# A change to a kernel

A Trainium2 kernel in raw Bass for eight cores. Each change is traced through the code before it is run; then its result is given, and at the end why.

## The inputs

From the reference program:

~~~python
kernel_name = 'mk_seq_postln_d1_jaxref_1024_c0ec82'
~~~

The reference program's inputs, by name, type and shape, before any split over the cores:

~~~text
L0_attn_resid: float32 [8, 4096, 1024]
L0_attn_W_Q: float32 [1024, 16, 64]
L0_attn_W_K: float32 [1024, 8, 64]
L0_attn_W_V: float32 [1024, 8, 64]
L0_attn_W_out: float32 [64, 16, 1024]
L0_attn_b_out: float32 [1024]
L0_ffn_wqkv: float32 [2, 1024, 1536]
L0_ffn_q_scale: float32 [2, 64]
L0_ffn_k_scale: float32 [2, 64]
L0_ffn_wo: float32 [2, 512, 1024]
L0_ffn_ln_g: float32 [2, 1024]
L0_ffn_ln_b: float32 [2, 1024]
L0_ffn_w1: float32 [2, 1024, 5460]
L0_ffn_b1: float32 [2, 5460]
L0_ffn_w2: float32 [2, 2730, 1024]
L0_ffn_b2: float32 [2, 1024]
~~~

## The kernel

This version passes the check below. Parts that the changes do not touch are left out, as marked.

~~~python
import numpy as np
import ml_dtypes
from contextlib import ExitStack
import concourse.bass as bass
import concourse.mybir as mybir
from concourse.bass_utils import run_bass_kernel_spmd
F32 = mybir.dt.float32
BF16 = mybir.dt.bfloat16
AF = mybir.ActivationFunctionType
ALU = mybir.AluOpType
T = 4096
D = 1024
NC = 8
QB = 512
NQB = T // QB
EPS = 1e-5
XW = 4160
XO = 64
NJ = 22
JW = [128] * 21 + [42]
HID = 2730
DEBUG = False
class Count:
    def __init__(self, sem):
        self.sem = sem
        self.val = 0
def p1_step_parts(b, s):
    if s < 4 * b:
        return [(s, 0, 512, 0, None)]
    if s == 4 * b:
        return [(4 * b, 0, 512, 0, 0)]
    if s == 4 * b + 1:
        return [(4 * b + 1, 128, 384, 128, 128), (4 * b + 3, 384, 128, 0, 0)]
    return [(4 * b + 2, 256, 256, 256, 256)]
def p1_first_col(b, s):
    return 256 if s == 4 * b + 2 else 0
def p1_plan():
    steps, start = [], []
    for b in range(NQB):
        start.append(len(steps))
        for p in range(8):
            for s in range(4 * b + 3):
                steps.append((b, p, s))
    start.append(len(steps))
    parts = {}
    def put(it, unit, c0=0, c1=NC):
        parts.setdefault(it, []).append((unit, c0, c1))
    def spread(its, group):
        pieces = []
        for u in group:
            n = 1 if u[0] in ("AT", "CT") else NC
            pieces += [(u, c) for c in range(n)]
        for i, (u, c) in enumerate(pieces):
            it = its[(i * len(its)) // len(pieces)]
            if u[0] in ("AT", "CT"):
                put(it, u)
            elif it in parts and parts[it][-1][0] == u and parts[it][-1][2] == c:
                parts[it][-1] = (u, parts[it][-1][1], c + 1)
            else:
                put(it, u, c, c + 1)
    for b in range(NQB):
        nxt, bef = b + 1 < NQB, b >= 1
        n = 4 * b + 3
        K = [("K", b + 1, i) for i in range(4)] if nxt else []
        V = [("V", b + 1, i) for i in range(4)] if nxt else []
        AT = [("AT", b + 1, i) for i in range(4)] if nxt else []
        W = [("W", b - 1, i) for i in range(8)] if bef else []
        CT = [("CT", b - 1, i) for i in range(4)] if bef else []
        groups = [AT[0:2] + V[0:2] + AT[2:4], W[0:2], W[2:4] + CT[0:1], W[4:6] + CT[1:2],
                  W[6:8] + CT[2:3], K[0:2] + CT[3:4], K[2:4], V[2:4]]
        for p in range(8):
            i0 = start[b] + p * n + 2
            if b == 0 and p == 0:
                for i in range(2, 8):
                    put(i // 2 - 1, ("Q", 0, i))
            if p == 0 and bef:
                put(i0, ("Q", b, 7))
            elif p >= 1 and nxt:
                put(i0, ("Q", b + 1, p - 1))
            spread(range(i0 + 1, i0 + n) if n > 3 else range(i0, i0 + n), groups[p])
    for i in range(8):
        put(start[NQB] + 6 + i // 2, ("W", NQB - 1, i))
    for i in range(4):
        put(start[NQB] + 14 + i, ("CT", NQB - 1, i))
    return steps, start, parts
def p1_outer_attention(nc, dr, ident_bf, mk):
    ctx = ExitStack()
    en = ctx.enter_context
    sems = []
    def sem(n):
        sems.append(nc.alloc_semaphore(name="p1_" + n))
        return sems[-1]
    wq_s = en(nc.sbuf_tensor("a_wq", [128, NC, D], BF16))
    wk_s = en(nc.sbuf_tensor("a_wk", [128, NC, 512], BF16))
    wv_s = en(nc.sbuf_tensor("a_wv", [128, NC, 512], BF16))
    wo_s = en(nc.sbuf_tensor("a_wo", [128, NC, D], BF16))
    bo_s = en(nc.sbuf_tensor("a_bo", [128, D], F32))
    kt = en(nc.sbuf_tensor("a_kt", [128, 4, T], BF16))
    vt = en(nc.sbuf_tensor("a_vt", [128, T // 128, 4, 192], BF16))
    qt = en(nc.sbuf_tensor("a_qt", [128, 8, 512], BF16))
    xT = en(nc.sbuf_tensor("a_xT", [128, NC, 512], BF16))
    xin = en(nc.sbuf_tensor("a_xin", [128, 2, D], BF16))
    pt = en(nc.sbuf_tensor("a_pt", [128, 4, 2, 512], BF16))
    zc = en(nc.sbuf_tensor("a_zc", [128, 2, 512], F32))
    rd = en(nc.sbuf_tensor("a_rd", [128, 512], F32))
    zt = en(nc.sbuf_tensor("a_zt", [128, 2, 8, 512], BF16))
    y = en(nc.sbuf_tensor("a_y", [128, 4, D], F32))
    yb = en(nc.sbuf_tensor("a_yb", [128, 2, D], BF16))
    xs = en(nc.sbuf_tensor("a_xs", [128, NC, 256], BF16))
    st = en(nc.sbuf_tensor("a_st", [128, 4, 12], F32))
    mv = en(nc.sbuf_tensor("a_mv", [128, 4, 4], F32))
    ps_s = [en(nc.psum_tensor(f"a_pss{i}", [128, 2, 512], F32)) for i in range(2)]
    ps_z = [en(nc.psum_tensor(f"a_psz{i}", [128, 512], F32)) for i in range(2)]
    ps_f = [en(nc.psum_tensor(f"a_psf{i}", [128, 512], F32)) for i in range(2)]
    w_in = [sem(f"w_in{i}") for i in range(5)]
    bo_in = sem("bo_in")
    x_in = [sem(f"x_in{i}") for i in range(2)]
    xr_in = [sem(f"xr_in{i}") for i in range(4)]
    x1_out = [sem(f"x1_out{i}") for i in range(4)]
    xt_out = sem("xt_out")
    ones_set = sem("ones_set")
    res_set = sem("res_set")
    s_done = sem("s_done")
    e_done = sem("e_done")
    pv_done = sem("pv_done")
    z_copied = sem("z_copied")
    den_ln = sem("den_ln")
    den_inv = sem("den_inv")
    zt_done = sem("zt_done")
    f_done = sem("f_done")
    f_free = sem("f_free")
    y_var = sem("y_var")
    y_ln = sem("y_ln")
    y_rstd = sem("y_rstd")
    y_norm = sem("y_norm")
    yb_set = sem("yb_set")
    v_own = sem("v_own")
    steps, start, parts = p1_plan()
    NG = len(steps)
    last_it = max(max(parts), NG + 4)
    n_st = lambda b: 4 * b + 3
    pair_last = [start[b] + (p + 1) * n_st(b) - 1 for b in range(NQB) for p in range(8)]
    pv_at = {}
    for g, (b, p, s) in enumerate(steps):
        pv_at.setdefault(g + (3 if s == 0 else 2), []).append(g)
    first_units = ([("AT", 0, i) for i in range(4)] + [("K", 0, i) for i in range(4)]
                   + [("Q", 0, i) for i in range(2)] + [("V", 0, i) for i in range(4)])
    units = {it: [u for u, _c0, c1 in parts[it] if c1 == NC] for it in sorted(parts)}
    order = first_units + [u for it in sorted(units) for u in units[it]]
    unit_no = {u: i for i, u in enumerate(order)}
    w_tile_it = {}
    for it in units:
        for kind, b, i in units[it]:
            if kind == "W" and i % 2 == 1:
                w_tile_it[b, i // 2] = it
    def unit_done(kind, b, i):
        return unit_no[kind, b, i] + 1
    with nc.Block() as blk:
        @blk.gpsimd
        def _(g):
            def load_x(tile):
                if tile >= 2:
                    g.wait_ge(f_done, unit_done("AT", (tile - 2) // 4, (tile - 2) % 4))
                g.dma_start(xin[:, tile % 2, :], dr["resid"][tile * 128:(tile + 1) * 128, :]
                            ).then_inc(x_in[tile % 2], 16)
            def add_bias(b, i):
                g.wait_ge(xr_in[i], 16 * (b + 1))
                g.tensor_tensor(y[:, i, :], y[:, i, :], bo_s[:, :], ALU.add).then_inc(res_set, 1)
            g.memset(vt[:, :, :, 64:128], 1.0).then_inc(ones_set, 1)
            for tile in range(4):
                load_x(tile)
            g.dma_start(wk_s[:, :, :], dr["wk"]).then_inc(w_in[0], 16)
            g.dma_start(wq_s[:, :, 0:256], dr["wq"][:, :, 0:256]).then_inc(w_in[2], 16)
            g.dma_start(wv_s[:, :, :], dr["wv"]).then_inc(w_in[1], 16)
            g.dma_start(wq_s[:, :, 256:512], dr["wq"][:, :, 256:512]).then_inc(w_in[4], 16)
            g.dma_start(wq_s[:, :, 512:D], dr["wq"][:, :, 512:D]).then_inc(w_in[4], 16)
            load_x(4)
            load_x(5)
            for c in range(0, NC, 2):
                g.dma_start(wo_s[:, c:c + 2, :], dr["wo"][:, c:c + 2, :]).then_inc(w_in[3], 16)
            g.wait_ge(bo_in, 16)
            for b in range(NQB + 1):
                for tile in range(4 * b + 6, min(4 * b + 8, 4 * NQB)):
                    load_x(tile)
                if b >= 1:
                    for i in range(4):
                        add_bias(b - 1, i)
                for tile in range(4 * b + 8, min(4 * b + 10, 4 * NQB)):
                    load_x(tile)
        @blk.sync
        def _(sy):
            sy.dma_start(bo_s[:, :], dr["bout"]).then_inc(bo_in, 16)
            for i in range(4):
                sy.dma_start(y[:, i, :], dr["resid"][i * 128:(i + 1) * 128, :]
                             ).then_inc(xr_in[i], 16)
            def store_x1(b, i):
                t0 = (4 * b + i) * 128
                sy.wait_ge(y_norm, 4 * b + i + 1)
                sy.dma_start(dr["x1"][1 + t0:1 + t0 + 128, :], y[:, i, :]).then_inc(x1_out[i], 16)
            def store_xT(b, h):
                t0 = b * 512 + h * 256
                sy.wait_ge(f_free, unit_done("CT", b, 2 * h + 1))
                sy.dma_start(dr["xT1"][:, XO + t0:XO + t0 + 256]
                             .rearrange("(c p) j -> p c j", p=128), xs[:, :, :]
                             ).then_inc(xt_out, 16)
            for b in range(NQB):
                for i in range(3):
                    store_x1(b, i)
                store_xT(b, 0)
                store_x1(b, 3)
                for i in range(4):
                    if b + 1 < NQB:
                        t0 = (4 * (b + 1) + i) * 128
                        sy.wait_ge(x1_out[i], 16 * (b + 1))
                        sy.wait_ge(yb_set, 4 * b + i + 1)
                        sy.dma_start(y[:, i, :], dr["resid"][t0:t0 + 128, :]
                                     ).then_inc(xr_in[i], 16)
                store_xT(b, 1)
            for i in range(4):
                sy.wait_ge(x1_out[i], 16 * NQB)
            sy.wait_ge(xt_out, 32 * NQB)
        @blk.tensor
        def _(t):
            def wait_bank(n):
                if n >= 2:
                    t.wait_ge(f_free, n - 1)
            def unit(kind, b, i, c0=0, c1=NC):
                n = unit_no[kind, b, i]
                out = ps_f[n % 2]
                if c0 == 0:
                    wait_bank(n)
                if kind == "AT":
                    tile = 4 * b + i
                    t.wait_ge(x_in[tile % 2], 16 * (tile // 2 + 1))
                    for c in range(NC):
                        inst = t.transpose(out[:, :].bitcast(BF16)[:, c * 128:(c + 1) * 128],
                                           xin[:, tile % 2, c * 128:(c + 1) * 128],
                                           ident_bf[:, :])
                elif kind == "CT":
                    t.wait_ge(yb_set, 4 * b + i + 1)
                    for c in range(NC):
                        inst = t.transpose(out[:, :].bitcast(BF16)[:, c * 128:(c + 1) * 128],
                                           yb[:, i % 2, c * 128:(c + 1) * 128], ident_bf[:, :])
                elif kind == "K":
                    if c0 == 0:
                        t.wait_ge(w_in[0], 16)
                        t.wait_ge(f_free, unit_done("AT", b, 3))
                    for c in range(c0, c1):
                        inst = t.matmul(out[:, :], wk_s[:, c, i * 128:(i + 1) * 128], xT[:, c, :],
                                        start=(c == 0), stop=(c == NC - 1))
                elif kind == "V":
                    if c0 == 0:
                        t.wait_ge(w_in[1], 16)
                        t.wait_ge(f_free, unit_done("AT", b, i))
                    for c in range(c0, c1):
                        inst = t.matmul(out[:, :], xT[:, c, i * 128:(i + 1) * 128], wv_s[:, c, :],
                                        start=(c == 0), stop=(c == NC - 1))
                elif kind == "Q":
                    if c0 == 0:
                        t.wait_ge(w_in[2], 16)
                        if i >= 2:
                            t.wait_ge(w_in[4], 32)
                        t.wait_ge(f_free, unit_done("AT", b, 3))
                    for c in range(c0, c1):
                        inst = t.matmul(out[:, :], wq_s[:, c, i * 128:(i + 1) * 128], xT[:, c, :],
                                        start=(c == 0), stop=(c == NC - 1))
                else:
                    if c0 == 0:
                        t.wait_ge(w_in[3], 64)
                        t.wait_ge(zt_done, 16 * (b + 1))
                    tile, h = i // 2, i % 2
                    for c in range(c0, c1):
                        inst = t.matmul(out[:, :], zt[:, b % 2, c, tile * 128:(tile + 1) * 128],
                                        wo_s[:, c, h * 512:(h + 1) * 512],
                                        start=(c == 0), stop=(c == NC - 1))
                if c1 == NC:
                    inst.then_inc(f_done, 1)
            def scores(g):
                b, p, s = steps[g]
                if g >= 2:
                    t.wait_ge(e_done, g - 1)
                if s == 0:
                    t.wait_ge(f_free, unit_done("Q", b, p))
                    if p == 0:
                        t.wait_ge(f_free, unit_done("K", b, 3))
                parts = p1_step_parts(b, s)
                masked = [q for q in parts if q[4] is not None]
                for n, (k, q0, w, c0, _m) in enumerate(parts):
                    for h in range(2):
                        inst = t.matmul(ps_s[g % 2][:, h, c0:c0 + w],
                                        kt[h * 64:h * 64 + 64, p // 2, k * 128:(k + 1) * 128],
                                        qt[h * 64:h * 64 + 64, p, q0:q0 + w],
                                        start=(n == 0), stop=not masked, skip_group_check=True)
                for n, (_k, _q, _w, _c, m) in enumerate(masked):
                    for h in range(2):
                        inst = t.matmul(ps_s[g % 2][:, h, m:m + 128], ident_bf[:, :], mk[:, :],
                                        start=False, stop=(n == len(masked) - 1),
                                        skip_group_check=True)
                inst.then_inc(s_done, 1)
            def values(g):
                b, p, s = steps[g]
                pi = 8 * b + p
                t.wait_ge(e_done, g + 1)
                if s == 0:
                    t.wait_ge(ones_set, 1)
                    t.wait_ge(f_free, unit_done("V", b, 3))
                    if pi >= 1:
                        t.wait_ge(z_copied, 2 * pi)
                parts = p1_step_parts(b, s)
                for n, (k, q0, w, c0, _m) in enumerate(parts):
                    for h in range(2):
                        inst = t.matmul(ps_z[h][:, q0:q0 + w],
                                        vt[:, k, p // 2, h * 64:h * 64 + 128],
                                        pt[:, g % 4, h, c0:c0 + w],
                                        start=(s == 0 and n == 0),
                                        stop=(s == n_st(b) - 1), skip_group_check=True)
                inst.then_inc(pv_done, 1)
            for u in first_units:
                unit(*u)
            for it in range(last_it + 1):
                if it < NG:
                    scores(it)
                for u, c0, c1 in parts.get(it, []):
                    unit(*u, c0, c1)
                for g in pv_at.get(it, []):
                    values(g)
        @blk.scalar
        def _(s):
            def den(pi):
                s.wait_ge(z_copied, 2 * (pi + 1))
                if pi >= 1:
                    s.wait_ge(zt_done, 2 * pi)
                s.activation(rd[0:64, :], zc[64:128, 0, :], AF.Ln).then_inc(den_ln, 1)
                s.activation(rd[64:128, :], zc[0:64, 1, :], AF.Ln).then_inc(den_ln, 1)
                s.wait_ge(den_ln, 2 * (pi + 1))
                s.activation(rd[:, :], rd[:, :], AF.Exp, scale=-1.0).then_inc(den_inv, 1)
            def rstd(b, i):
                n = 4 * b + i
                s.wait_ge(y_var, n + 1)
                s.activation(mv[:, i, 2:3], mv[:, i, 2:3], AF.Ln).then_inc(y_ln, 1)
                s.wait_ge(y_ln, n + 1)
                s.activation(mv[:, i, 3:4], mv[:, i, 2:3], AF.Exp, scale=-0.5
                             ).then_inc(y_rstd, 1)
            for it in range(last_it + 4):
                if it < NG:
                    b, p, si = steps[it]
                    lo = p1_first_col(b, si)
                    s.wait_ge(s_done, it + 1)
                    if it >= 4:
                        s.wait_ge(pv_done, it - 3)
                    s.activation(pt[:, it % 4, :, lo:512], ps_s[it % 2][:, :, lo:512], AF.Exp,
                                 scale=0.125).then_inc(e_done, 1)
                for pi in range(8 * NQB):
                    if pair_last[pi] + 3 == it:
                        den(pi)
                for (b, i), at in w_tile_it.items():
                    if at + 1 == it:
                        rstd(b, i)
        @blk.vector
        def _(v):
            own = Count(v_own)
            def unit_out(kind, b, i):
                n = unit_no[kind, b, i]
                src = ps_f[n % 2]
                v.wait_ge(f_done, n + 1)
                if kind == "AT":
                    if i == 0 and b >= 1:
                        v.wait_ge(f_done, unit_done("Q", b - 1, 7))
                    v.tensor_copy(xT[:, :, i * 128:(i + 1) * 128],
                                  src[:, :].bitcast(BF16).rearrange("p (c j) -> p c j", c=NC)
                                  ).then_inc(f_free, 1)
                elif kind == "CT":
                    half = 2 * b + i // 2
                    if i % 2 == 0 and half >= 1:
                        v.wait_ge(xt_out, 16 * half)
                    v.tensor_copy(xs[:, :, (i % 2) * 128:(i % 2) * 128 + 128],
                                  src[:, :].bitcast(BF16).rearrange("p (c j) -> p c j", c=NC)
                                  ).then_inc(f_free, 1)
                elif kind == "K":
                    v.tensor_copy(kt[:, i, b * 512:(b + 1) * 512], src[:, :]).then_inc(f_free, 1)
                elif kind == "V":
                    v.tensor_copy(
                        bass.AP(vt, (4 * b + i) * 768,
                                [[(T // 128) * 768, 128], [192, 4], [128, 2], [1, 64]]),
                        src[:, :].rearrange("p (a e d) -> p a e d", a=4, e=2)
                    ).then_inc(f_free, 1)
                elif kind == "Q":
                    if b >= 1:
                        v.wait_ge(s_done, pair_last[8 * (b - 1) + i] + 1)
                    v.tensor_copy(qt[:, i, :], src[:, :]).then_inc(f_free, 1)
                else:
                    tile, h = i // 2, i % 2
                    v.wait_ge(res_set, 4 * b + tile + 1)
                    v.tensor_tensor(y[:, tile, h * 512:(h + 1) * 512], src[:, :],
                                    y[:, tile, h * 512:(h + 1) * 512], ALU.add
                                    ).then_inc(f_free, 1)
                    v.wait_ge(f_free, n + 1)
                    v.bn_stats(st[:, tile, h * 6:h * 6 + 6], y[:, tile, h * 512:(h + 1) * 512]
                               ).then_inc(v_own, 1)
                    own.val += 1
                    if h == 1:
                        v.wait_ge(v_own, own.val)
                        v.bn_aggr(mv[:, tile, 0:2], st[:, tile, :]).then_inc(v_own, 1)
                        own.val += 1
                        v.wait_ge(v_own, own.val)
                        v.tensor_scalar(mv[:, tile, 2:3], mv[:, tile, 1:2], EPS, None, ALU.add
                                        ).then_inc(y_var, 1)
            def z_copy(pi):
                v.wait_ge(pv_done, pair_last[pi] + 1)
                if pi >= 1:
                    v.wait_ge(zt_done, 2 * pi)
                for h in range(2):
                    v.tensor_copy(zc[:, h, :], ps_z[h][:, :]).then_inc(z_copied, 1)
            def z_scale(pi):
                b, p = pi // 8, pi % 8
                v.wait_ge(den_inv, pi + 1)
                if b >= 2:
                    v.wait_ge(f_done, unit_done("W", b - 2, 7))
                v.tensor_tensor(zt[0:64, b % 2, p, :], zc[0:64, 0, :], rd[0:64, :], ALU.mult
                                ).then_inc(zt_done, 1)
                v.tensor_tensor(zt[64:128, b % 2, p, :], zc[64:128, 1, :], rd[64:128, :], ALU.mult
                                ).then_inc(zt_done, 1)
            def normalize(b, i):
                n = 4 * b + i
                v.wait_ge(y_rstd, n + 1)
                v.tensor_scalar(y[:, i, :], y[:, i, :], mv[:, i, 0:1], mv[:, i, 3:4],
                                ALU.subtract, ALU.mult).then_inc(y_norm, 1)
                v.wait_ge(y_norm, n + 1)
                if n >= 2:
                    v.wait_ge(f_done, unit_done("CT", (n - 2) // 4, (n - 2) % 4))
                v.tensor_copy(yb[:, i % 2, :], y[:, i, :]).then_inc(yb_set, 1)
            for u in first_units:
                unit_out(*u)
            for it in range(last_it + 6):
                for pi in range(8 * NQB):
                    if min(pair_last[pi] + 5, (pair_last + [1 << 30])[pi + 1] + 2) == it:
                        z_scale(pi)
                for u in units.get(it, []):
                    unit_out(*u)
                for pi in range(8 * NQB):
                    if pair_last[pi] + 2 == it:
                        z_copy(pi)
                for (b, i), at in w_tile_it.items():
                    if at + 3 == it:
                        normalize(b, i)
    ctx.close()
    nc.clear_and_free_semaphores(sems)
    nc.all_engine_barrier()
def p2_step_parts(tb, s):
    if tb == 0:
        return [[(4, 0, 512, 0, 0)],
                [(5, 128, 384, 128, 0), (7, 384, 128, 0, 0)],
                [(6, 256, 256, 256, 0)]][s]
    return [[(4, 0, 512, 0, 0)],
            [(3, 0, 512, 384, 1)],
            [(5, 128, 384, 128, 0), (0, 0, 128, 0, 1)],
            [(7, 384, 128, 384, 0), (2, 0, 384, 256, 1)],
            [(6, 256, 256, 256, 0), (1, 0, 256, 128, 1)]][s]
def p2_column(tb, s, n, q0):
    return 0 if tb == 0 and s == 1 and n == 1 else q0
def p2_first_col(tb, s):
    return 256 if tb == 0 and s == 2 else 0
def p2_plan():
    steps, start = [], []
    for tb in range(NQB):
        start.append(len(steps))
        for p in range(4):
            for s in range(5 if tb else 3):
                steps.append((tb, p, s))
    start.append(len(steps))
    units = {}
    def new_block(tb):
        return ([("QK", tb, m) for m in range(8)] + [("V", tb, i) for i in range(4)]
                + [("SS", tb, 0)] + [("IB", tb, m) for m in (0, 4, 1, 5, 2, 6, 3, 7)])
    for tb in range(NQB):
        qk = [("QK", tb + 1, m) for m in range(8)] if tb + 1 < NQB else []
        rest = new_block(tb + 1)[8:] if tb + 1 < NQB else []
        wo = [("W", tb - 1, i) for i in range(8)] if tb else []
        if rest and wo:
            order = (qk + [rest[0], wo[0], rest[1], wo[1], rest[4], rest[2], wo[2], rest[3], wo[3]]
                     + [rest[5], wo[4], rest[6], wo[5], rest[7], wo[6], rest[8], wo[7]] + rest[9:])
        elif rest:
            order = qk + rest[:2] + [rest[4]] + rest[2:4] + rest[5:]
        else:
            order = wo
        weight = {"QK": 8, "V": 8, "SS": 8, "IB": 1, "W": 4}
        total = sum(weight[u[0]] for u in order)
        first = 5 if not rest else 0
        n, run = start[tb + 1] - start[tb] - first, 0
        for u in order:
            units.setdefault(start[tb] + first + (run * n) // total, []).append(u)
            run += weight[u[0]]
    for i in range(8):
        units.setdefault(start[NQB] + 5 + i // 2, []).append(("W", NQB - 1, i))
    return steps, start, units, new_block(0)
def p2_inner_attention(nc, dr, layer, x_in_d, xT_d, x_out_d, ident_bf, mk_i):
    ctx = ExitStack()
    en = ctx.enter_context
    L = str(layer)
    sems = []
    def sem(n):
        sems.append(nc.alloc_semaphore(name=f"p2{L}_{n}"))
        return sems[-1]
    sb = lambda n, shape, dt: en(nc.sbuf_tensor(f"b{L}_{n}", shape, dt))
    w_s = sb("w", [128, NC, 1536], BF16)
    wo_s = sb("wo", [128, 4, D], BF16)
    sc = sb("sc", [128, 4], F32)
    sel = sb("sel", [128, 8, 128], BF16)
    selb = sb("selb", [128, 8, 128], BF16)
    xs = sb("xs", [128, 2, NC, 512], BF16)
    qf = sb("qf", [128, 4, 512], F32)
    t1 = sb("t1", [128, 8, 512], F32)
    sh = sb("sh", [128, 2, 512], F32)
    sq = sb("sq", [128, 8, 512], BF16)
    ssr = sb("ssr", [16, 512], F32)
    inv = sb("inv", [128, 512], BF16)
    tabs = sb("tabs", [128, 2, 4, 512], F32)
    qt = sb("qt", [128, 2, 4, 512], BF16)
    kt = sb("kt", [128, 4, 3, 512], BF16)
    vt = sb("vt", [128, 12, 4, 192], BF16)
    pt = sb("pt", [128, 4, 2, 512], BF16)
    zc = sb("zc", [128, 2, 512], F32)
    rd = sb("rd", [128, 512], F32)
    zt = sb("zt", [128, 2, 4, 512], BF16)
    xr = sb("xr", [128, 4, D], F32)
    ps_s = [en(nc.psum_tensor(f"b{L}_pss{i}", [128, 2, 512], F32)) for i in range(2)]
    ps_z = [en(nc.psum_tensor(f"b{L}_psz{i}", [128, 512], F32)) for i in range(2)]
    ps_f = [en(nc.psum_tensor(f"b{L}_psf{i}", [128, 512], F32)) for i in range(2)]
    wq_in = sem("wq_in")
    wv_in = sem("wv_in")
    wo_in = sem("wo_in")
    con_in = sem("con_in")
    x_in = [sem(f"x_in{i}") for i in range(2)]
    tab_in = [sem(f"tab_in{i}") for i in range(2)]
    tab_set = sem("tab_set")
    xr_in = [sem(f"xr_in{i}") for i in range(4)]
    x_out = [sem(f"x_out{i}") for i in range(4)]
    ones_set = sem("ones_set")
    inv_zero = sem("inv_zero")
    s_done = sem("s_done")
    e_done = sem("e_done")
    pv_done = sem("pv_done")
    f_done = sem("f_done")
    qf_set = sem("qf_set")
    sq_set = sem("sq_set")
    f_out = sem("f_out")
    t1_set = sem("t1_set")
    sh_set = sem("sh_set")
    sh_sin = sem("sh_sin")
    rot_done = sem("rot_done")
# ... lines 551 to 555 left out
    zt_done = sem("zt_done")
    steps, start, units, first_units = p2_plan()
    NG = len(steps)
    last_it = max(max(units), NG + 4)
    n_st = lambda tb: 5 if tb else 3
    pair_last = [start[tb] + (p + 1) * n_st(tb) - 1 for tb in range(NQB) for p in range(4)]
    pv_at = {}
    for g, (tb, p, s) in enumerate(steps):
        pv_at.setdefault(g + 2, []).append(g)
    order = first_units + [u for it in sorted(units) for u in units[it]]
    unit_no = {u: i for i, u in enumerate(order)}
    qk_count = {u: i + 1 for i, u in enumerate(u for u in order if u[0] == "QK")}
    out_count = {u: i + 1 for i, u in enumerate(u for u in order if u[0] != "QK")}
    def out_of(kind, tb, i):
        return out_count[kind, tb, i]
    def unit_done(kind, tb, i):
        return unit_no[kind, tb, i] + 1
    with nc.Block() as blk:
        @blk.gpsimd
        def _(g):
            def fold(tb):
                g.wait_ge(tab_in[tb % 2], 16 * (tb // 2 + 1))
                for i in range(4):
                    g.tensor_scalar(tabs[:, tb % 2, i, :], tabs[:, tb % 2, i, :], sc[:, i:i + 1],
                                    None, ALU.mult).then_inc(tab_set, 1)
            def rotate(tb, m):
                n = 8 * tb + m
                side = 2 * (m // 4)
                g.wait_ge(tab_set, 4 * (tb + 1))
                g.wait_ge(sh_set, n + 1)
                g.tensor_tensor(sh[:, n % 2, :], sh[:, n % 2, :], tabs[:, tb % 2, side + 1, :],
                                ALU.mult).then_inc(sh_sin, 1)
                g.wait_ge(sh_sin, n + 1)
                g.wait_ge(t1_set, n + 1)
                g.tensor_tensor(t1[:, m, :], t1[:, m, :], sh[:, n % 2, :], ALU.add
                                ).then_inc(rot_done, 1)
            for c in range(0, NC, 2):
                g.dma_start(w_s[:, c:c + 2, 0:1024], dr["wqkv"][:, c:c + 2, 0:1024]
                            ).then_inc(wq_in, 16)
            for c in range(0, NC, 4):
                g.dma_start(w_s[:, c:c + 4, 1024:1536], dr["wqkv"][:, c:c + 4, 1024:1536]
                            ).then_inc(wv_in, 16)
            for c in range(0, 4, 2):
                g.dma_start(wo_s[:, c:c + 2, :], dr["wo_i"][:, c:c + 2, :]).then_inc(wo_in, 16)
            g.memset(vt[:, :, :, 64:128], 1.0).then_inc(ones_set, 1)
            g.wait_ge(con_in, 48)
            for tb in range(NQB):
                fold(tb)
                for m in range(8):
                    rotate(tb, m)
        @blk.sync
        def _(sy):
            def load_x(tb):
                if tb >= 2:
                    sy.wait_ge(f_done, max(unit_done("V", tb - 2, 3), unit_done("QK", tb - 2, 7)))
                c0 = XO + tb * 512
                sy.dma_start(xs[:, tb % 2, 0:4, :],
                             xT_d[0:512, c0:c0 + 512].rearrange("(c p) j -> p c j", p=128)
                             ).then_inc(x_in[tb % 2], 16)
                sy.dma_start(xs[:, tb % 2, 4:8, :],
                             xT_d[512:1024, c0 - 1:c0 + 511]
                             .rearrange("(c p) j -> p c j", p=128)).then_inc(x_in[tb % 2], 16)
            def load_tab(tb):
                if tb >= 2:
                    sy.wait_ge(rot_done, 8 * (tb - 1))
                sy.dma_start(tabs[:, tb % 2, :, :], dr["tabs"][:, :, tb * 512:(tb + 1) * 512]
                             ).then_inc(tab_in[tb % 2], 16)
            def load_res(tb, i):
                t0 = 1 + (4 * tb + i) * 128
                if tb >= 1:
                    sy.wait_ge(x_out[i], 16 * tb)
                sy.dma_start(xr[:, i, :], x_in_d[t0:t0 + 128, :]).then_inc(xr_in[i], 16)
            load_x(0)
            sy.dma_start(sc[:, :], dr["sc"]).then_inc(con_in, 16)
            sy.dma_start(sel[:, :, :], dr["sel"]).then_inc(con_in, 16)
            sy.dma_start(selb[:, :, :], dr["selb"]).then_inc(con_in, 16)
            load_tab(0)
            load_x(1)
            load_tab(1)
            for i in range(4):
                load_res(0, i)
            for tb in range(NQB):
                if tb >= 1:
                    for i in range(4):
                        t0 = 1 + (4 * (tb - 1) + i) * 128
                        sy.wait_ge(f_out, out_of("W", tb - 1, 2 * i + 1))
                        sy.dma_start(x_out_d[t0:t0 + 128, :], xr[:, i, :]).then_inc(x_out[i], 16)
                if tb + 2 < NQB:
                    load_x(tb + 2)
                    load_tab(tb + 2)
                if tb >= 1:
                    for i in range(4):
                        load_res(tb, i)
            for i in range(4):
                t0 = 1 + (4 * (NQB - 1) + i) * 128
                sy.wait_ge(f_out, out_of("W", NQB - 1, 2 * i + 1))
                sy.dma_start(x_out_d[t0:t0 + 128, :], xr[:, i, :]).then_inc(x_out[i], 16)
            for i in range(4):
                sy.wait_ge(x_out[i], 16 * NQB)
        @blk.tensor
        def _(t):
            def unit(kind, tb, i):
                n = unit_no[kind, tb, i]
                out = ps_f[n % 2]
                if n >= 2:
                    before = order[n - 2]
                    if before[0] == "QK":
                        t.wait_ge(qf_set, qk_count[before])
                    else:
                        t.wait_ge(f_out, out_count[before])
                if kind in ("QK", "V"):
                    t.wait_ge(x_in[tb % 2], 32 * (tb // 2 + 1))
                if kind == "QK":
                    t.wait_ge(wq_in, 64)
                    for c in range(NC):
                        inst = t.matmul(out[:, :], w_s[:, c, i * 128:(i + 1) * 128],
                                        xs[:, tb % 2, c, :], start=(c == 0), stop=(c == NC - 1))
                elif kind == "V":
                    t.wait_ge(wv_in, 32)
                    for c in range(NC):
                        inst = t.matmul(out[:, :], xs[:, tb % 2, c, i * 128:(i + 1) * 128],
                                        w_s[:, c, 1024:1536], start=(c == 0), stop=(c == NC - 1))
                elif kind == "SS":
                    t.wait_ge(con_in, 48)
                    for m in range(8):
                        t.wait_ge(sq_set, 8 * tb + m + 1)
                        inst = t.matmul(out[:, :], sel[:, m, :], sq[:, m, :],
                                        start=(m == 0), stop=(m == 7))
                elif kind == "IB":
                    t.wait_ge(inv_zero, 1)
                    t.wait_ge(inv_set, tb + 1)
                    inst = t.matmul(out[:, :], selb[:, i, :], inv[:, :], start=True, stop=True)
                else:
                    t.wait_ge(wo_in, 32)
                    t.wait_ge(zt_done, 8 * (tb + 1))
                    tile, h = i // 2, i % 2
                    for c in range(4):
                        inst = t.matmul(out[:, :], zt[:, tb % 2, c, tile * 128:(tile + 1) * 128],
                                        wo_s[:, c, h * 512:(h + 1) * 512],
                                        start=(c == 0), stop=(c == 3))
                inst.then_inc(f_done, 1)
            def key_tile(tb, k):
                return (tb * 4 + k - 4) % 12
            def scores(g):
                tb, p, s = steps[g]
                if g >= 2:
                    t.wait_ge(e_done, g - 1)
                if s == 0:
                    t.wait_ge(f_out, max(out_of("IB", tb, p), out_of("IB", tb, p + 4)))
                parts = p2_step_parts(tb, s)
                for n, (k, q0, w, _m, _a) in enumerate(parts):
                    slot, c0 = key_tile(tb, k), p2_column(tb, s, n, q0)
                    for h in range(2):
                        t.matmul(ps_s[g % 2][:, h, c0:c0 + w],
                                 kt[h * 64:h * 64 + 64, p, slot // 4,
                                    (slot % 4) * 128:(slot % 4) * 128 + 128],
                                 qt[h * 64:h * 64 + 64, tb % 2, p, q0:q0 + w],
                                 start=(n == 0), stop=False, skip_group_check=True)
                for n, (_k, q0, _w, m, a) in enumerate(parts):
                    for h in range(2):
                        inst = t.matmul(ps_s[g % 2][:, h, m:m + 128], ident_bf[:, :], mk_i[:, a, :],
                                        start=False, stop=(n == len(parts) - 1),
                                        skip_group_check=True)
                inst.then_inc(s_done, 1)
            def values(g):
                tb, p, s = steps[g]
                pi = 4 * tb + p
                t.wait_ge(e_done, g + 1)
                if s == 0:
                    t.wait_ge(ones_set, 1)
                    t.wait_ge(f_out, out_of("V", tb, 3))
                    if pi >= 1:
                        t.wait_ge(z_copied, 2 * pi)
                for n, (k, q0, w, _m, _a) in enumerate(p2_step_parts(tb, s)):
                    c0 = p2_column(tb, s, n, q0)
                    for h in range(2):
                        inst = t.matmul(ps_z[h][:, q0:q0 + w],
                                        vt[:, key_tile(tb, k), p, h * 64:h * 64 + 128],
                                        pt[:, g % 4, h, c0:c0 + w], start=(s == 0 and n == 0),
                                        stop=(s == n_st(tb) - 1), skip_group_check=True)
                inst.then_inc(pv_done, 1)
            for u in first_units:
                unit(*u)
            for it in range(last_it + 1):
                if it < NG:
                    scores(it)
                for u in units.get(it, []):
                    unit(*u)
                for g in pv_at.get(it, []):
                    values(g)
        @blk.scalar
        def _(s):
# ... lines 748 to 761 left out
            def norm(tb):
# ... lines 763 to 768 left out
                s.activation(inv[0:16, :], ssr[:, :], AF.Exp, scale=-0.5).then_inc(inv_set, 1)
            def den(pi):
                s.wait_ge(z_copied, 2 * (pi + 1))
                if pi >= 1:
                    s.wait_ge(zt_done, 2 * pi)
                s.activation(rd[0:64, :], zc[64:128, 0, :], AF.Ln).then_inc(den_ln, 1)
                s.activation(rd[64:128, :], zc[0:64, 1, :], AF.Ln).then_inc(den_ln, 1)
                s.wait_ge(den_ln, 2 * (pi + 1))
                s.activation(rd[:, :], rd[:, :], AF.Exp, scale=-1.0).then_inc(den_inv, 1)
            for kind, tb, i in first_units:
                if kind == "QK":
                    take_qk(tb, i)
                elif kind == "SS":
                    norm(tb)
            for it in range(last_it + 4):
                if it < NG:
                    tb, p, si = steps[it]
                    lo = p2_first_col(tb, si)
# ... lines 787 to 789 left out
                    s.activation(pt[:, it % 4, :, lo:512], ps_s[it % 2][:, :, lo:512], AF.Exp,
                                 scale=8.0).then_inc(e_done, 1)
                for kind, tb, i in units.get(it - 1, []):
                    if kind == "SS":
                        norm(tb)
                for kind, tb, i in units.get(it, []):
                    if kind == "QK":
                        take_qk(tb, i)
                for pi in range(4 * NQB):
                    if pair_last[pi] + 3 == it:
                        den(pi)
        @blk.vector
        def _(v):
            def unit_out(kind, tb, i):
                n = unit_no[kind, tb, i]
                src = ps_f[n % 2]
                if kind == "QK":
                    k = 8 * tb + i
                    v.wait_ge(tab_set, 4 * (tb + 1))
                    v.wait_ge(qf_set, k + 1)
                    if tb >= 1:
                        v.wait_ge(f_out, out_of("IB", tb - 1, i))
                    v.tensor_tensor(t1[:, i, :], qf[:, k % 4, :], tabs[:, tb % 2, 2 * (i // 4), :],
                                    ALU.mult).then_inc(t1_set, 1)
                    if k >= 2:
                        v.wait_ge(rot_done, k - 1)
                    v.stream_shuffle(sh[:, k % 2, :], qf[:, k % 4, :],
                                     [(j + 16) % 32 for j in range(32)]).then_inc(sh_set, 1)
                    return
                v.wait_ge(f_done, n + 1)
                if kind == "V":
                    if tb >= 2:
                        v.wait_ge(pv_done, start[tb - 1])
                    v.tensor_copy(
                        bass.AP(vt, ((4 * tb + i) % 12) * 768,
                                [[12 * 768, 128], [192, 4], [128, 2], [1, 64]]),
                        src[:, :].rearrange("p (a e d) -> p a e d", a=4, e=2)
                    ).then_inc(f_out, 1)
                elif kind == "SS":
                    if tb >= 1:
                        v.wait_ge(inv_set, tb)
                    v.tensor_scalar(ssr[:, :], src[0:16, :], 1e-24, None, ALU.max
                                    ).then_inc(f_out, 1)
                elif kind == "IB":
                    v.wait_ge(rot_done, 8 * tb + i + 1)
                    if tb >= 2:
                        v.wait_ge(s_done, start[tb - 1])
                    dest = qt[:, tb % 2, i, :] if i < 4 else kt[:, i - 4, tb % 3, :]
                    v.tensor_tensor(dest, src[:, :], t1[:, i, :], ALU.mult).then_inc(f_out, 1)
                else:
                    tile, h = i // 2, i % 2
                    v.wait_ge(xr_in[tile], 16 * (tb + 1))
                    v.tensor_tensor(xr[:, tile, h * 512:(h + 1) * 512], src[:, :],
                                    xr[:, tile, h * 512:(h + 1) * 512], ALU.add
                                    ).then_inc(f_out, 1)
            def z_copy(pi):
                v.wait_ge(pv_done, pair_last[pi] + 1)
                if pi >= 1:
                    v.wait_ge(zt_done, 2 * pi)
                for h in range(2):
                    v.tensor_copy(zc[:, h, :], ps_z[h][:, :]).then_inc(z_copied, 1)
# ... lines 851 to 860 left out
            for u in first_units:
                unit_out(*u)
            for it in range(last_it + 4):
                for pi in range(4 * NQB):
                    if pair_last[pi] + 4 == it:
                        z_scale(pi)
                for u in units.get(it, []):
                    unit_out(*u)
                for pi in range(4 * NQB):
                    if pair_last[pi] + 2 == it:
                        z_copy(pi)
    ctx.close()
    nc.clear_and_free_semaphores(sems)
    nc.all_engine_barrier()
TB = 1024
NB = T // TB
NT = TB // 128
NW = 12
NH = 3
NY = 4
def p3_plan():
    order = []
    for q in range(NB):
        for j in range(NJ):
            for h in range(2):
                order += [("g", q, j, h), ("a", q, j, h)]
        for i in range(NT):
            for h in range(2):
                order.append(("y", q, i, h))
    return order
def p3_inner_ffn(nc, dr, layer, x_in_d, x_out_d, xT_out_d, x1_d, out_d, ident_bf):
    ctx = ExitStack()
    en = ctx.enter_context
    L = str(layer)
    final = out_d is not None
    sems = []
    def sem(n):
        sems.append(nc.alloc_semaphore(name=f"p3{L}_{n}"))
        return sems[-1]
    sb = lambda n, shape, dt: en(nc.sbuf_tensor(f"c{L}_{n}", shape, dt))
    w2_s = sb("w2", [128, NJ, D], BF16)
# ... lines 902 to 920 left out
    ps = [en(nc.psum_tensor(f"c{L}_ps{i}", [128, 512], F32)) for i in range(6)]
    ps_t = [en(nc.psum_tensor(f"c{L}_pst{i}", [128, 512], F32)) for i in range(2)]
# ... lines 923 to 965 left out
    def unit_done(*u):
        return unit_no[u] + 1
    with nc.Block() as blk:
        @blk.gpsimd
        def _(g):
            def load_w1(n):
                q, j, a = n // (2 * NJ), (n % (2 * NJ)) // 2, n % 2
                if n >= NW:
                    old = n - NW
                    g.wait_ge(m_done, unit_done("ga"[old % 2], old // (2 * NJ),
                                                (old % (2 * NJ)) // 2, 1))
                g.dma_start(w1_s[:, n % NW, :, :], dr["w1"][2 * j + a, :, :, :]
                            ).then_inc(w1_in[n % NW], 16)
            def add_bias(n):
                g.wait_ge(y_in[n % NY], 16 * (n // NY + 1))
                if final:
                    g.tensor_tensor(y[:, n % NY, :], y[:, n % NY, :], b2r[:, :], ALU.add
                                    ).then_inc(y_part, 1)
                    g.wait_ge(y_part, n + 1)
                    g.wait_ge(x1_in[n % 2], 16 * (n // 2 + 1))
                    g.tensor_tensor(y[:, n % NY, :], y[:, n % NY, :], x1t[:, n % 2, :], ALU.add
                                    ).then_inc(y_bias, 1)
                else:
                    g.tensor_tensor(y[:, n % NY, :], y[:, n % NY, :], b2r[:, :], ALU.add
                                    ).then_inc(y_bias, 1)
            for n in range(NW):
                load_w1(n)
                g.dma_start(w2_s[:, n, :], dr["w2"][:, n, :]).then_inc(w2_in, 16)
            for n in range(NW, NJ):
                g.dma_start(w2_s[:, n, :], dr["w2"][:, n, :]).then_inc(w2_in, 16)
            g.wait_ge(con_in, 48)
            for q in range(NB):
                n0 = q * 2 * NJ + NW
                for n in range(n0, n0 + 2 * NJ):
                    if n - n0 == NJ:
                        add_bias(q * NT)
                        add_bias(q * NT + 1)
                    if n < NB * 2 * NJ:
                        load_w1(n)
                for i in range(2, NT):
                    add_bias(q * NT + i)
# ... lines 1007 to 1134 left out
            def rstd(n):
                s.wait_ge(h_var, n + 1)
                s.activation(hmv[:, n % 2, 2:3], hmv[:, n % 2, 2:3], AF.Ln).then_inc(h_ln, 1)
                s.wait_ge(h_ln, n + 1)
                s.activation(hmv[:, n % 2, 3:4], hmv[:, n % 2, 2:3], AF.Exp, scale=-0.5
                             ).then_inc(h_rstd, 1)
# ... lines 1141 to 1280 left out
STAGES = ("p1", "p20", "p30", "p21", "p31")
EXT = set()
def STAGE_IN():
    made = {"p1": ("x1", "xT1"), "p20": ("x2",), "p30": ("x3", "xT3"), "p21": ("x4",)}
    return {t: t.replace("T", "") for s, ts in made.items() if s not in STAGES for t in ts}
def build_program():
    nc = bass.Bass("TRN2", target_bir_lowering=False)
    def given(name, shape, dt=F32):
        return nc.dram_tensor(name, shape, dt, kind="ExternalInput").ap()
    def between(name, shape, dt, made, *used):
        wanted = [u for u in used if u in STAGES]
        if made not in STAGES and not wanted:
            return None
        if made in STAGES:
            kind = "Internal" if wanted else "ExternalOutput"
# ... lines 1296 to 1298 left out
        return nc.dram_tensor(name, shape, dt, kind=kind).ap()
# ... lines 1300 to 1324 left out
    with ExitStack() as ctx:
        en = ctx.enter_context
        ident_bf = en(nc.sbuf_tensor("ident_bf", [128, 128], BF16))
        mk_do = en(nc.sbuf_tensor("mk_do", [128, 128], BF16))
        mk_i = en(nc.sbuf_tensor("mk_i", [128, 2, 128], BF16))
        zcol = en(nc.sbuf_tensor("zcol", [128, XO], BF16))
        boot = en(nc.semaphore("boot"))
        row_out = en(nc.semaphore("row_out"))
        zero_set = en(nc.semaphore("zero_set"))
        with nc.Block() as blk:
            @blk.vector
            def _(v):
                v.memset(zcol[:, :], 0.0).then_inc(zero_set, 1)
            @blk.sync
            def _(sy):
                sy.dma_start(ident_bf[:, :], dr["ident"]).then_inc(boot, 16)
                sy.dma_start(mk_do[:, :], dr["mask_do"]).then_inc(boot, 16)
                sy.dma_start(mk_i[:, :, :], dr["mask_i"]).then_inc(boot, 16)
                sy.wait_ge(zero_set, 1)
                n_out = 0
                for x, made in ((dr["x2"], "p20"), (dr["x4"], "p21")):
                    if made in STAGES:
                        sy.dma_start(x[0:1, :].rearrange("a (p j) -> (a p) j", p=32),
                                     zcol[0:32, :].bitcast(F32)).then_inc(row_out, 16)
                        n_out += 16
                for xT, made in ((dr["xT1"], "p1"), (dr["xT3"], "p30")):
                    if made in STAGES:
                        for c in range(NC):
                            sy.dma_start(xT[c * 128:(c + 1) * 128, 0:XO], zcol[:, :]
                                         ).then_inc(row_out, 16)
                            n_out += 16
                sy.wait_ge(boot, 48)
                sy.wait_ge(row_out, n_out)
# ... lines 1358 to 1365 left out
        if "p31" in STAGES:
            p3_inner_ffn(nc, la[1], 1, dr["x4"], None, None, dr["x1"], out, ident_bf)
    return nc
def kernel(**inputs):
    f32 = lambda n: np.asarray(inputs[n], np.float32)
    resid_full = np.ascontiguousarray(f32("L0_attn_resid"))
    B = resid_full.shape[0]
    def chunks(a):
        return np.ascontiguousarray(a.reshape(NC, 128, -1).transpose(1, 0, 2))
    hperm = np.zeros(D, np.int64)
    for h in range(16):
# ... lines 1377 to 1390 left out
    tabs = np.stack([np.tile(a[:, dims].T, (2, 1)) for a in
# ... lines 1392 to 1412 left out
    for l in range(2):
# ... lines 1414 to 1419 left out
        shared[f"sc{l}"] = np.ascontiguousarray(np.stack(
            [np.tile(a, 2) for a in (qs[dims], qs[dims ^ 32], ks[dims], ks[dims ^ 32])], axis=1))
# ... lines 1422 to 1438 left out
    res = run_bass_kernel_spmd(nc, in_maps, core_ids=list(range(B)))
    return np.stack([np.asarray(r["out"], np.float32) for r in res.results], axis=0)
~~~

## The check

Each version is built for the chip and then run in the instruction-level simulator with its race detector on. The run must end, and the outputs must be finite and agree with the reference within bounds. A version can fail by a data race, a semaphore race, a deadlock, NaN or inf, wrong values, a read of memory that it has not written, or a refusal by the build. The simulator fills memory that was never written with NaN and refuses most reads of bytes that still belong to an earlier tile.

## Change 1, to the kernel above

~~~diff
--- before.py
+++ after.py
@@ -58,6 +58,8 @@
                 parts[it][-1] = (u, parts[it][-1][1], c + 1)
             else:
                 put(it, u, c, c + 1)
+    def handover(first):
+        return first + 2 + first % 2
     for b in range(NQB):
         nxt, bef = b + 1 < NQB, b >= 1
         n = 4 * b + 3
@@ -67,9 +69,9 @@
         W = [("W", b - 1, i) for i in range(8)] if bef else []
         CT = [("CT", b - 1, i) for i in range(4)] if bef else []
         groups = [AT[0:2] + V[0:2] + AT[2:4], W[0:2], W[2:4] + CT[0:1], W[4:6] + CT[1:2],
-                  W[6:8] + CT[2:3], K[0:2] + CT[3:4], K[2:4], V[2:4]]
+                  W[6:8] + CT[2:3], K[0:2], K[2:4] + CT[3:4], V[2:4]]
         for p in range(8):
-            i0 = start[b] + p * n + 2
+            i0, i1 = handover(start[b] + p * n), handover(start[b] + p * n + n)
             if b == 0 and p == 0:
                 for i in range(2, 8):
                     put(i // 2 - 1, ("Q", 0, i))
@@ -77,7 +79,7 @@
                 put(i0, ("Q", b, 7))
             elif p >= 1 and nxt:
                 put(i0, ("Q", b + 1, p - 1))
-            spread(range(i0 + 1, i0 + n) if n > 3 else range(i0, i0 + n), groups[p])
+            spread(range(i0 + 1, i1) if n > 3 else range(i0, i1), groups[p])
     for i in range(8):
         put(start[NQB] + 6 + i // 2, ("W", NQB - 1, i))
     for i in range(4):
@@ -140,6 +142,7 @@
     last_it = max(max(parts), NG + 4)
     n_st = lambda b: 4 * b + 3
     pair_last = [start[b] + (p + 1) * n_st(b) - 1 for b in range(NQB) for p in range(8)]
+    pair_round = [(at + 2) // 2 * 2 for at in pair_last]
     pv_at = {}
     for g, (b, p, s) in enumerate(steps):
         pv_at.setdefault(g + (3 if s == 0 else 2), []).append(g)
@@ -317,13 +320,15 @@
                 inst.then_inc(pv_done, 1)
             for u in first_units:
                 unit(*u)
-            for it in range(last_it + 1):
-                if it < NG:
+            for r in range(0, last_it + 2, 2):
+                for it in range(r, min(r + 2, NG)):
                     scores(it)
-                for u, c0, c1 in parts.get(it, []):
-                    unit(*u, c0, c1)
-                for g in pv_at.get(it, []):
-                    values(g)
+                for it in (r, r + 1):
+                    for u, c0, c1 in parts.get(it, []):
+                        unit(*u, c0, c1)
+                for it in (r, r + 1):
+                    for g in pv_at.get(it, []):
+                        values(g)
         @blk.scalar
         def _(s):
             def den(pi):
@@ -341,8 +346,11 @@
                 s.wait_ge(y_ln, n + 1)
                 s.activation(mv[:, i, 3:4], mv[:, i, 2:3], AF.Exp, scale=-0.5
                              ).then_inc(y_rstd, 1)
-            for it in range(last_it + 4):
-                if it < NG:
+            for r in range(0, last_it + 6, 2):
+                for pi in range(8):
+                    if pair_round[pi] + 2 == r:
+                        den(pi)
+                for it in range(r, min(r + 2, NG)):
                     b, p, si = steps[it]
                     lo = p1_first_col(b, si)
                     s.wait_ge(s_done, it + 1)
@@ -350,11 +358,11 @@
                         s.wait_ge(pv_done, it - 3)
                     s.activation(pt[:, it % 4, :, lo:512], ps_s[it % 2][:, :, lo:512], AF.Exp,
                                  scale=0.125).then_inc(e_done, 1)
-                for pi in range(8 * NQB):
-                    if pair_last[pi] + 3 == it:
+                for pi in range(8, 8 * NQB):
+                    if pair_round[pi] + 2 == r:
                         den(pi)
                 for (b, i), at in w_tile_it.items():
-                    if at + 1 == it:
+                    if at // 2 * 2 + 2 == r:
                         rstd(b, i)
         @blk.vector
         def _(v):
@@ -431,17 +439,18 @@
                 v.tensor_copy(yb[:, i % 2, :], y[:, i, :]).then_inc(yb_set, 1)
             for u in first_units:
                 unit_out(*u)
-            for it in range(last_it + 6):
+            for r in range(0, last_it + 8, 2):
                 for pi in range(8 * NQB):
-                    if min(pair_last[pi] + 5, (pair_last + [1 << 30])[pi + 1] + 2) == it:
+                    if min(pair_round[pi] + 4, (pair_round + [1 << 30])[pi + 1]) == r:
                         z_scale(pi)
-                for u in units.get(it, []):
-                    unit_out(*u)
+                for it in (r, r + 1):
+                    for u in units.get(it, []):
+                        unit_out(*u)
                 for pi in range(8 * NQB):
-                    if pair_last[pi] + 2 == it:
+                    if pair_round[pi] == r:
                         z_copy(pi)
                 for (b, i), at in w_tile_it.items():
-                    if at + 3 == it:
+                    if at // 2 * 2 + 4 == r:
                         normalize(b, i)
     ctx.close()
     nc.clear_and_free_semaphores(sems)
~~~

### Trace

1. The hunks, in order.
 - `handover(first)` is added: `first + 2 + first % 2`, which is always even.
 - `groups`: CT 3 moves from group 5 to the end of group 6.
 - `i0, i1` come from `handover`, and each group is spread up to `i1` instead of `i0 + n`.
 - `pair_round` is added.
 - PE runs rounds of two: two `scores`, then the units of both its, then the `values` of both (`ps_s`, `ps_f`, `ps_z`).
 - ACT runs rounds, with `den` before the exps for pi < 8 and after them otherwise; `rstd` is rescheduled (`pt`, `rd`, `mv`).
 - DVE runs rounds: `z_scale`, the units of both its, `z_copy`, `normalize` (`zt`, `zc`, `y`, `yb`).

 No tensor shape, semaphore or wait is edited.

2. Plan, block 0 (n = 3). Pair starts are 0, 3, ..., 21. `i0` is 2, 6, 8, 12, 14, 18, 20, 24 and the last `i1` is `handover(24)` = 26. The ranges have 4 or 2 its, so none is empty. Q(0,2..7) sit at its 0, 1, 2; pair 2 starts at step 6, so they come in time. Each `i1` equals the next pair's `i0`, so the split units of two groups never interleave, and Q is put at `i0` before the spread.

3. Do units still precede their consumers at a block change? V(b+1,3) ends by it `i1 - 1`. At start 24 that is 25, in round 24. `values(24)` has s = 0, so it is due at 27, round 26. For an odd start S, V ends by S+2 (round S+1) and values are due at S+3, an even round of its own. Starts are in fact all multiples of 8. K(b+1,3) lies in group 6, before `scores(start[b+1])`. Q(b+1,0..6) come at `i0` of pairs 1..7, and Q(b+1,7) at `handover(start[b+1])`, before pair 7.

4. Is xT overwritten while still read? AT's copy with i = 0 has `v.wait_ge(f_done, unit_done("Q", b - 1, 7))`. Q(1,7) is at 26, V(1,3) by 25, and the AT(2,·) start at 27. All K, V and Q readers of block 1 precede Q(1,7) in `order`, and the Trainium skill states that matmuls complete in program order. The wait covers them.

5. Order agreement. `order` sorts units by it. PE and DVE both visit r, then r+1, and each list in its own order, so `f_done` and `f_free` counts keep their meaning. `wait_bank` asks for `f_free >= n - 1`, meaning unit n-2 has been evacuated from bank n%2. A split unit waits only at c0 == 0, and no other unit enters between its pieces.

6. PE and ACT in rounds. In round r, `scores(r+1)` waits `e_done >= r`, so exps through r-1 suffice, and those belong to ACT's prior round. Values due in round r reach at most g = r-1, again an exp of the prior round. `pv_at` puts s = 0 and s = 1 of one pair at the same it in ascending order, so `pv_done` stays ordered. Exp 7 waits `pv_done >= 4`, which needs `values(3)`, s = 0, due at 6: it is in PE round 6, after units 6 and 7. Those units need DVE round 6.

7. Does that close a cycle? DVE round 6 opens with `z_scale(0)`: pair_round is 4, 6, 10, 12, 16, 18, 22, 24, and min(8, 6) = 6. It waits `den_inv >= 1`. `den(0)` is in ACT round 6 (4 + 2), but pi < 8 places it before exps 6 and 7. It needs `z_copied >= 2`, from the end of DVE round 4, which needs `values(2)` in PE round 4. No edge goes back to PE round 6, so no cycle exists. Pair 2 repeats the pattern at round 12: `den(2)` needs `z_copy(2)` and `z_scale(1)`, both in DVE round 10.

8. Long pairs. pi = 7: pr 24, next 32, so scale is at 28 and den at 26. pi = 8: pr 32, next 38, so scale is at 36, and den comes after the exps of 34. Those exps need PE round 34 at most, which needs DVE up to 34, and the scale comes only in 36. Every later gap is at least 6, so this distance holds. The last, pi = 63: pair_last 1087, pr 1088, den 1090, scale 1092; W(7,0) at 1094 then finds `zt_done` 128.

9. zc, rd and z PSUM. `z_copy(pi)` waits `zt_done >= 2 * pi`. `z_scale(pi-1)` is at a round no later than pr(pi) and comes first in that round, so DVE does not wait on itself. PE's first values of pair pi come in round pr(pi-1)+2 and wait `z_copied >= 2 * pi`, given in DVE round pr(pi-1). `den` waits `zt_done` before overwriting rd.

10. pt and ps_s. Exp g still waits `pv_done >= g - 3` before slot g%4 is reused, and scores g wait exp g-2 for bank g%2. Two score steps in a row use two different tensors, so PE and ACT are not put on one bank unordered.

11. W, normalize and CT, block 1 (n = 7). The `i0` are 26, 34, 40, 48, 54, 62, 68, 76. W1 ends by 39, normalize 0 comes in round 42, and CT0 is at the end of pair 2's range, it 47, round 46. W5 ends at 53: rstd round 54, normalize 56; CT2 is at 61. CT1 is at 53, while W3 ended by 47 and its normalize is in round 50, before round 52. CT3, now last in pair 6, is well after tile 3's normalize. In later blocks the ranges are longer.

12. What depends on CT3 being later? `store_xT(b,1)` waits `f_free` of CT 3; next block's CT0 waits `xt_out`; next block's tile 1 normalize waits CT3's `f_done`. The SP reloads of y do not stand behind the same block's CT3; their own waits are `yb_set` and `x1_out`. Pair 6 of one block precedes pair 1 of the next, so the chain moves forward.

13. The tail. W(7,·) are at 1094..1097. Normalize of tiles 0 and 1 is in round 1098, and of tiles 2 and 3 in 1100. Tile 2 waits `f_done` of CT(7,0), at PE round 1102: can it run? CT0 needs only `yb_set` 29 and the W6 bank, both from earlier DVE rounds, and CT1 needs yb 30 and the W7 bank. Both run, then tiles 2 and 3 normalize, then CT2 and CT3. With last_it = 1105, PE ends with r = 1106, ACT reaches 1110 and DVE 1112, so nothing is cut off.

14. Buffer waits kept: qt still has `s_done` of the old pair (each `i0` is at least two past it), yb has CT's `f_done`, zt has W(b-2,7), and y's biased residual has `res_set`. GpSimd's order of loads and bias adds is untouched; AT(b+1,2) still follows the load that AT(b+1,0) releases.

15. Weighing. Data hazards keep their semaphores, so the exposure is a deadlock from the new order. The riskiest place is DVE round 6, where `z_scale(0)` blocks units that PE round 6 needs; `for pi in range(8): if pair_round[pi] + 2 == r: den(pi)` ahead of the exps closes it. No fault was found in the printed lines; the body of the later stages is unchanged. The forecast is a pass.

Verdict before the run: it passes the check (chance of passing: 90 in 100).

### Result

The version passed the check. It also gave the right result on a Trainium2 chip.

## Why change 1 passed

A near version deadlocked:

~~~text
DeadlockException: Deadlock detected!
simulate(): machine quiescent with 5 timeline(s) still parked — deadlock:
  Core 0: PE waits for DVE, DVE waits for ACT, ACT waits for PE.
  Core 0: PE is stuck at I-974 (EventSemaphore, just before kernel.py:252): p1_f_free (Sem130) is 30 and must be >= 31. DVE I-14651 (TensorCopy, kernel.py:395) would add 1, but comes 5 instructions after I-14646, where DVE is stuck; 225 more instructions would add to it.
[cut]
~~~

From that version to this one:

~~~diff
--- before.py
+++ after.py
@@ -70,5 +70,5 @@
         CT = [("CT", b - 1, i) for i in range(4)] if bef else []
         groups = [AT[0:2] + V[0:2] + AT[2:4], W[0:2], W[2:4] + CT[0:1], W[4:6] + CT[1:2],
-                  W[6:8] + CT[2:3], K[0:2] + CT[3:4], K[2:4], V[2:4]]
+                  W[6:8] + CT[2:3], K[0:2], K[2:4] + CT[3:4], V[2:4]]
         for p in range(8):
             i0, i1 = handover(start[b] + p * n), handover(start[b] + p * n + n)
@@ -348,4 +348,7 @@
                              ).then_inc(y_rstd, 1)
             for r in range(0, last_it + 6, 2):
+                for pi in range(8):
+                    if pair_round[pi] + 2 == r:
+                        den(pi)
                 for it in range(r, min(r + 2, NG)):
                     b, p, si = steps[it]
@@ -356,5 +359,5 @@
                     s.activation(pt[:, it % 4, :, lo:512], ps_s[it % 2][:, :, lo:512], AF.Exp,
                                  scale=0.125).then_inc(e_done, 1)
-                for pi in range(8 * NQB):
+                for pi in range(8, 8 * NQB):
                     if pair_round[pi] + 2 == r:
                         den(pi)
~~~

The near version stops in round 18; round 24, with units 36, 37 and 38 behind `z_scale(6)`, would repeat it. After 14 first units, Q(0,2..7) are 14–19, AT and V are 20–25, and Q(1,0..4) are 26–30. K(1,0) and K(1,1) are 31 and 32.

Round 18 holds its 18 and 19, so units 30, 31 and 32. Unit 32 waits `f_free` >= 31, which is unit 30's copy. That is the near version's message: 30, must be >= 31. DVE round 18 opens with `z_scale(4)`, since min(16 + 4, 18) = 18, and it waits `den_inv` >= 5. From that wait, two multiplies and two waits lead to unit 30's copy, matching "5 instructions after I-14646".

`den(4)` is due in ACT round 16 + 2 = 18. The near version put it after exps 18 and 19. Exp 19 waits `pv_done` >= 16, so `values(15)`, due at 18, which PE issues after its units. The message confirms PE, DVE, ACT, PE; exp 19 as ACT's place is likely, since that line is cut.

The loop `for pi in range(8)` ahead of the exps breaks the cycle. `den(4)` then needs only `z_copy(4)` of DVE round 16 and `z_scale(3)`, also of round 16, since min(12 + 4, 16) = 16. The CT 3 move is empty in block 0. The rule, in-order queues against semaphore waits, follows from the code.

The trace in hindsight. The forecast was right. Step 7 decided it, with the right line for the wrong round.

Step 6 is false: "Those units need DVE round 6". Only Q(1,0), unit 26, sits there. Its bank wait is `f_free` >= 25 and its AT wait 26, both met by DVE round 4.

Step 15 repeats it: "`z_scale(0)` blocks units that PE round 6 needs". Round 6 would not deadlock with `den` last. Round 18, with three units, would, and step 7's "Pair 2 repeats the pattern" misses it: round 12 has one unit, 28, needing `f_free` >= 27, from DVE round 6.

The pass settles the tail of step 13. No step rested on left-out lines. No second fault was named.

To carry over. When a loop over three engines is regrouped into rounds, find the round with three or more units on two PSUM banks and trace whether the copy freeing the first sits behind a wait whose supplier needs work issued after those units.
